# A change to a kernel

A Trainium2 kernel in raw Bass. Each change is traced through the code before it is run; then its result is given, and at the end why.

## The inputs

From the reference program:

~~~python
kernel_name = 'mk_gnn_resnorm_d4_gnn_r16_9fa0d0'
~~~

The reference program's inputs, by name, type and shape:

~~~text
x: float32 [6250, 64]
src: int32 [206250]
dst: int32 [206250]
edge_attr_64: float32 [206250, 64]
L0_gnn_W: float32 [64, 64]
L0_gnn_b: float32 [64]
L0_gnn_gamma: float32 [64]
L0_gnn_beta: float32 [64]
L1_gnn_Kv2v: float32 [4, 64, 64]
L1_gnn_Ke2v: float32 [4, 64, 64]
L1_gnn_Vv2v: float32 [4, 64, 64]
L1_gnn_Ve2v: float32 [4, 64, 64]
L1_gnn_Wu: float32 [4, 128, 128]
L1_gnn_bu: float32 [4, 128]
L1_gnn_ln_g: float32 [4, 128]
L1_gnn_ln_b: float32 [4, 128]
L1_gnn_Wm: float32 [4, 128, 64]
L1_gnn_bm: float32 [4, 64]
L1_gnn_mln_g: float32 [4, 64]
L1_gnn_mln_b: float32 [4, 64]
L1_gnn_Wc: float32 [256, 64]
L1_gnn_bc: float32 [64]
L1_gnn_bn_g: float32 [64]
L1_gnn_bn_b: float32 [64]
L2_gnn_W: float32 [64, 64]
L2_gnn_b: float32 [64]
L3_gnn_beta: float32 [1]
~~~

## The kernel

This version passes the check below. Parts that the changes do not touch are left out, as marked.

~~~python
from contextlib import ExitStack
import concourse.bass as bass
from concourse import mybir
F32 = mybir.dt.float32
BF16 = mybir.dt.bfloat16
I32 = mybir.dt.int32
ALU = mybir.AluOpType
ACT = mybir.ActivationFunctionType
AX = mybir.AxisListType.X
DVE = mybir.EngineType.DVE
PE = mybir.EngineType.PE
P = 128
N = 6250
E = 206250
D = 64
H = 4
G = 4
U = 4
T = -(-E // (P * U * G)) * U * G
NG = T // G
NBK = NG // U
NC = -(-N // P)
NP = NC * P
WIN = P
NW = NP + G * WIN
RUN = 256
RUNS = T * P // RUN
EDGES = NC + 1
PART = 10
NB = 7
BC = NC // NB
ROW1 = D + H * D
PAIR = D + 2 * H * D
SUM3 = D + 1
EPS = 1e-5
EPS1 = 128 * EPS
EPS_NORM = 1e-12
NBLK = -(-NP // 512)
TC = [min(P, T - i) for i in range(0, T, P)]
S = 8
R = T // S
SU = 4
KEY = 13
DUP = 256.0
DD = 7
CH_N = 392
GRP = 4 * CH_N
HALF = 2 * GRP
SLOTS = 4
NU = -(-NC // 2)
W_N = 448
WIDE = 2 * W_N
NQ = NP // WIDE
ASLOTS = 4
XB = 4
BIG = 1.0e30
ARENA = 26112
MAGIC = float(0x5F3759DF)
assert NBK % 2 == 1 and NC == NB * BC and EDGES % PART == 0
assert T == S * R and R % SU == 2 and NP == 2 * HALF and NP == NQ * WIDE and N + S <= NP and N < 1 << KEY
def steps(eng, body, n, first, last=0, u=U, spare=0):
    for g in range(first):
        body(g, g // u, g % u, False)
    with eng.Fori(first // u, (n - spare) // u) as k:
        for s in range(u):
            body(u * k + s, k, s, True)
    for g in range(n - spare, n + last):
        body(g, g // u, g % u, False)
def after(eng, semaphore, value):
    if not isinstance(value, int) or value > 0:
        eng.wait_ge(semaphore, value)
def gnn(nc, a, out):
    ctx = ExitStack()
    with ctx:
        def sb(name, shape, dt=F32):
            return ctx.enter_context(nc.sbuf_tensor(name, shape, dt))
        def sem(name):
            return ctx.enter_context(nc.semaphore(name))
        def dram(name, shape, dt=F32):
            return nc.dram_tensor(name, shape, dt, kind="Internal").ap()
# ... lines 81 to 88 left out
        acc = sb("acc", [P, 2, NW])
# ... lines 90 to 143 left out
        def view(words, shape, parts=(0, P), dt=F32):
            at = arena[parts[0]:parts[1], top[0]:top[0] + words]
            top[0] += words
            at = at if dt == F32 else at.bitcast(dt)
            if len(shape) > 1:
                names = "abcde"[:len(shape)]
                at = at.rearrange(f"p ({' '.join(names)}) -> p {' '.join(names)}",
                                  **dict(zip(names, shape)))
            return at
# ... lines 153 to 189 left out
        both = arena[:, 0:NP]
# ... lines 191 to 194 left out
        nh_t = view(NP, [NP])
        shift_b = view(NP // 2, [NP // 2]).bitcast(BF16)
        nh_b = view(NU * P, [NU, P])
        far_w = [arena[:, top[0] + i * WIDE:top[0] + (i + 1) * WIDE].bitcast(BF16).rearrange(
            "p (a n) -> p a n", a=2) for i in range(2)]
        expo = [view(WIDE, [2, W_N]) for _ in range(XB)]
        den_e, den_o = view(WIDE, [WIDE]), view(WIDE, [WIDE])
        nh_two = arena[:, top[0] - 6 * WIDE:top[0] - 6 * WIDE + 2 * NC * D].rearrange("p (c a d) -> p c a d", a=2, d=D)
        top[0] = ARENA - ASLOTS * 2 * WIDE
        assert nh_two.shape[0] == P and 2 * NC * D <= ARENA - ASLOTS * 2 * WIDE - (NP + NP // 2 + NU * P)
        blk_a = [view(2 * WIDE, [2, WIDE]) for _ in range(ASLOTS)]
        top[0] = 2 * G * WIN
        pair = [view(G * PAIR, [G, PAIR]) for _ in range(U)]
# ... lines 208 to 223 left out
        psum = ctx.enter_context(nc.psum_tensor("psum", [P, 8, 512], F32))
# ... lines 225 to 257 left out
            def __init__(self, tag, slots):
                self.blk_in = [sem(f"blk_in{tag}_{i}") for i in range(slots)]
                self.used = sem(f"blk_used{tag}")
                self.sums = sem(f"half_sums{tag}")
                self.taken = sem(f"half_taken{tag}")
# ... lines 263 to 266 left out
        m_peak = sem("m_peak")
        x_in = [sem(f"adj_x_in{i}") for i in range(ASLOTS)]
        x_dots = sem("x_dots")
        x_exp = sem("x_exp")
        x_prob = sem("x_prob")
        x_used = sem("x_used")
        x_even = sem("x_den_even")
        x_odd = sem("x_den_odd")
        x_merged = sem("x_merged")
        x_sums = sem("x_sums")
        x_taken = sem("x_taken")
        idx_ready = sem("idx_ready1")
        dst_ready = sem("dst_ready1")
        kv_in = [sem(f"kv_in{s}") for s in range(U)]
# ... lines 281 to 292 left out
        chain1 = sem("chain1")
# ... lines 294 to 299 left out
        gm_ready = sem("gm_ready")
        o_done = sem("o_done")
        o_taken = sem("o_taken")
        chain2 = sem("chain2")
        sums1 = sem("sums1")
        added1 = sem("added1")
        y_affine = sem("y_affine")
        msg_ready = sem("msg_ready")
        CH = 15
        C2 = 1
        block = ctx.enter_context(nc.Block())
        loads = [
            (dst_t[:, :], a["dst_t"]),
# ... lines 313 to 322 left out
        ALL_IN = 16 * len(loads)
# ... lines 324 to 334 left out
        def bases(engine, tiles):
            _, regs = nc.values_load_multi_w_load_instructions(
                tiles, engines=(engine,), min_val=0, max_val=N,
                skip_runtime_bounds_check_because="destinations are nodes")
            return regs
        def stream_heads(engine):
            return [bases(engine, dst_t[0:1, j * R:j * R + 1])[0] for j in range(1, S)]
        key_runs = key_lin.rearrange("(j r e) -> r j e", j=S, r=R)
        def strided(t):
            return t.rearrange("p (j r) -> p j r", j=S)
        def sides(u):
            return range(min(2, NC - 2 * u))
        def rows_of(side):
            return slice(side * D, (side + 1) * D)
        def span(q, i):
            return slice(q * WIDE + i * W_N, q * WIDE + (i + 1) * W_N)
        def halves_of(half, i):
            return slice(half * HALF + i * CH_N, half * HALF + (i + 1) * CH_N)
        def group_bases(engine, g):
            first = dst_t[0:1, bass.ds(g * G, U * G)].rearrange("p (u t) -> p u t", t=G)[:, :, 0]
            return bases(engine, first)
        def block_offsets(engine, g):
            _, regs = nc.values_load_multi_w_load_instructions(
                offs[0:1, bass.ds(g * G, U * G)], engines=(engine,), min_val=0, max_val=(G - 1) * WIN,
                skip_runtime_bounds_check_because="every node has an edge, so a tile begins at most a window on")
            return regs
        @block.vector
        def _(dve):
            V = nc.vector
            def link(ins, mark=None):
                vcount[0] += 1
                ins.then_inc(dve_step, 1)
                dve.wait_ge(dve_step, vcount[0])
                if mark:
                    marks[mark] = vcount[0]
            def act_done(name):
                dve.wait_ge(act_step, act_number[name])
            def wide(v):
                return v.unsqueeze(2).to_broadcast([P, NC, D])
            def rows_norm(dst, src, spare, name):
                total, mean = small[:, 0:NC], dn[:, :]
                link(V.tensor_reduce(total, src, AX, ALU.add))
                link(V.tensor_scalar(mean, total, 1.0 / D, None, ALU.mult))
                link(V.tensor_tensor(src, src, wide(mean), ALU.subtract))
                link(V.tensor_tensor(spare, src, src, ALU.mult))
                link(V.tensor_reduce(total, spare, AX, ALU.add))
                link(V.tensor_scalar(total, total, 1.0 / D, EPS, ALU.mult, ALU.add), mark=name)
                act_done(name)
                link(V.reciprocal(mean, total))
                link(V.tensor_tensor(dst, src, wide(mean), ALU.mult), mark=name + "_out")
            def bn_vectors(name, gamma, beta, src):
                sizes = [(i, min(512, N - i)) for i in range(0, N, 512)]
                for j, (i, n) in enumerate(sizes):
                    link(V.bn_stats(bn_out[0:D, j, :], src[:, i:i + n]))
                mean, var = small[0:D, 50:51], small[0:D, 51:52]
                scale, shift_ = small[0:D, 54:55], small[0:D, 56:57]
                link(V.bn_aggr(small[0:D, 50:52], bn_out[0:D, 0:len(sizes), :].rearrange("p a b -> p (a b)")))
                link(V.tensor_scalar(var, var, EPS, None, ALU.add), mark=name)
                act_done(name)
                link(V.reciprocal(small[0:D, 53:54], var))
                link(V.tensor_tensor(scale, small[0:D, 53:54], gamma, ALU.mult))
                link(V.tensor_tensor(small[0:D, 55:56], scale, mean, ALU.mult))
                link(V.tensor_tensor(shift_, beta, small[0:D, 55:56], ALU.subtract), mark=name + "_vec")
                return scale, shift_
            def evict(name, *ops):
                for b in range(NB):
                    dve.wait_ge(pe_batch, pe_number[name, b])
                    for op in ops:
                        link(op(slice(b * BC, (b + 1) * BC), node_ps[b % 2]), mark=f"{name}{b}")
            def spaced(ps, n):
                return ps[:, 0:BC * P].rearrange("p (c d) -> p c d", c=BC)[:, :, 0:n]
            def one_hot(dst, g):
                return V.tensor_tensor(
                    dst, rel[:, bass.ds(g * G, G)].unsqueeze(2).to_broadcast([P, G, WIN]),
                    iota_f[:, :].unsqueeze(1).to_broadcast([P, G, WIN]), ALU.is_equal)
# ... lines 410 to 423 left out
            def count(values, n, c, counts):
                vcount[0] += 1
                V.tensor_scalar(below[c % PART][:, 0:n], values, node_f[:, c:c + 1], 0.0, ALU.is_le, ALU.add,
                                accum_out=counts[:, c:c + 1]).then_inc(dve_step, 1)
# ... lines 428 to 494 left out
            def hot(g, k, s):
                after(dve, hot_kept[s % 2], 16 * (2 * k + s // 2))
                one_hot(hot_out[s % 2], g).then_inc(hot_made, 1)
# ... lines 498 to 523 left out
            for z in range(2):
                dve.wait_ge(hot_kept[z], 16 * (NG // 2))
                dve.wait_ge(keys_kept[z], 16 * (NG // 2))
            def take_halves(d, to):
                for half in range(2):
                    for i in range(8):
                        dve.wait_ge(d.sums, 16 * half + 8 + i + 1)
                        link(V.tensor_copy(to[:, halves_of(half, i)], psum[:, i, 0:CH_N]))
                        dve.sem_inc(d.taken, 1)
            def add_heads(at_, mark):
                for j, head in enumerate(stream_heads(DVE)):
                    own = at_[:, bass.ds(head, 1)]
                    link(V.tensor_tensor(own, own, at_[:, N + 1 + j:N + 2 + j], ALU.add), mark=mark)
            take_halves(dense0, both)
            add_heads(both, "heads0")
            for half in range(2):
                dve.wait_ge(pe_batch, pe_number["fold0", half])
                own = acc[0:D, 0, half * HALF:(half + 1) * HALF].rearrange("p (i n) -> p i n", n=CH_N)
                link(V.tensor_tensor(own, own, psum[0:D, :, 0:CH_N], ALU.add), mark=f"fold0{half}")
# ... lines 543 to 563 left out
            Q = G * H
            def halves(p):
                return p.rearrange("p t (a n) -> p t a n", a=2)
            def product(k, s):
                z = s % 2
                dve.wait_ge(kv_in[s], 64 * (k + 1))
                dve.wait_ge(keys_in[s], 16 * (k + 1))
                dve.wait_ge(q_in[z], 64 * (2 * k + s // 2 + 1))
                V.tensor_tensor(halves(pair[s][:, :, D:PAIR]), halves(pair[s][:, :, D:PAIR]),
                                q[z].unsqueeze(2).to_broadcast([P, G, 2, H * D]), ALU.mult).then_inc(products, 1)
            held = []
            def sweep1(i, k, s, inside):
                now = [inside or 0 <= i - lag < NG for lag in range(5)]
                z, odd = s % 2, (s + 1) % 2
                if now[4] and s == 0:
                    held[:] = group_bases(DVE, i - 4)
                def stats(t):
                    for h in range(H):
                        V.bn_stats(st[:, t * H + h, :], halves(pair[s][:, :, D:PAIR])[:, t, :, h * D:(h + 1) * D]
                                   ).then_inc(stats1, 1)
                def gate_m(h):
                    dve.wait_ge(m_done, H * (i - 1) + h + 1)
                    dve.wait_ge(gated, H * (i - 1) + h + 1)
                    V.scalar_tensor_tensor(gm[odd][:, h, :, :].rearrange("p t n -> p (t n)"),
                                           psum[:, 4 + h % 2, :], cols[:, 0, h:h + 1],
                                           gate[:, h % 2, :], ALU.add, ALU.mult).then_inc(gm_ready, 1)
                def add():
                    dve.wait_ge(sums1, 2 * (i - 3))
                    after(dve, added1, i - 4)
                    own = acc[:, :, bass.ds(held[s], G * WIN)]
                    V.tensor_tensor(own, own, psum[:, 0:2, :], ALU.add).then_inc(added1, 1)
                if now[0]:
                    after(dve, chain1, i * CH)
                    dve.wait_ge(products, i + 1)
                    stats(0)
                    stats(1)
                if now[1]:
# ... lines 601 to 612 left out
                def small_step(ins):
                    ins.then_inc(chain1, 1)
                    n[0] += 1
                def settle():
                    dve.wait_ge(chain1, i * CH + n[0])
                if now[0]:
                    dve.wait_ge(stats1, Q * (i + 1))
# ... lines 620 to 654 left out
                    product(k + (s + 1) // U, (s + 1) % U)
                if now[3]:
                    V.tensor_tensor(y[odd], o_sb[odd], root[:, Q:2 * Q].unsqueeze(2).to_broadcast([P, Q, D]),
                                    ALU.mult).then_inc(chain2, 1)
                if now[1]:
                    gate_m(3)
                if now[4]:
                    add()
            product(0, 0)
            steps(dve, sweep1, NG, 8, 4, spare=U)
            dve.wait_ge(added1, NG)
            act_done(f"fm{NBLK - 1}")
            dve.wait_ge(xn_in, 16)
            scale, shift_ = bn_vectors("bn1", vecs[:, 4:5], vecs[:, 5:6], fm)
            link(V.tensor_scalar(fm, fm, scale, shift_, ALU.mult, ALU.add))
            link(V.scalar_tensor_tensor(fm, fm, 0.01, fm, ALU.mult, ALU.max), mark="y1_f")
            evict("y1_n", lambda c, ps: V.tensor_tensor(xa[:, c, :], spaced(ps, D), xn[:, c, :], ALU.add))
            link(V.tensor_tensor(xa, xa, xn, ALU.add))
# ... lines 673 to 707 left out
            for n in range(NU * NQ):
# ... lines 709 to 713 left out
                V.tensor_tensor(own, own, psum[:, 4 * b:4 * b + 4, 0:W_N].rearrange("p (i a) n -> p a i n", a=2)[:, 0:z],
                                ALU.max).then_inc(m_peak, 1)
            dve.wait_ge(m_peak, NU * NQ)
            link(V.tensor_tensor(peak, peak, acc[:, 1, 0:NP], ALU.max))
            for j, head in enumerate(heads):
# ... lines 719 to 734 left out
            def prob(n):
                m, i = n // 2, n % 2
                z = len(sides(m % NU))
                if i == 0:
                    dve.wait_ge(x_in[m % ASLOTS], 16 * (m // ASLOTS + 1))
                dve.wait_ge(x_exp, n + 1)
                own = expo[n % XB][:, 0:z, :]
                V.scalar_tensor_tensor(own, own, BIG, blk_a[m % ASLOTS][:, 0:z, i * W_N:(i + 1) * W_N],
                                       ALU.min, ALU.mult).then_inc(x_prob, 1)
            def sum_odd(n):
                m, i = n // 2, n % 2
                u, w = m % NU, m // NU
                if 2 * u + 1 == NC:
                    dve.wait_ge(x_odd, n)
                    dve.sem_inc(x_odd, 1)
                else:
                    dve.wait_ge(x_prob, n + 1)
                    own, new = den_o[:, i * W_N:(i + 1) * W_N], expo[n % XB][:, 1, :]
                    if u == 0:
                        after(dve, x_merged, w)
                        V.tensor_copy(own, new).then_inc(x_odd, 1)
                    else:
                        dve.wait_ge(x_odd, n - 1)
                        V.tensor_tensor(own, own, new, ALU.add).then_inc(x_odd, 1)
                if u == NU - 1 and i == 1:
                    dve.wait_ge(x_odd, n + 1)
                    dve.wait_ge(x_even, n + 1)
                    V.tensor_tensor(acc[:, 1, w * WIDE:(w + 1) * WIDE], den_e, den_o, ALU.add).then_inc(x_merged, 1)
            last = 2 * NU * NQ
            for n in range(last):
                prob(n)
                if n >= 1:
                    sum_odd(n - 1)
            sum_odd(last - 1)
            dve.wait_ge(x_taken, NQ)
            dve.wait_ge(x_merged, NQ)
            add_heads(acc[:, 1, 0:NP], "den3")
            add_heads(acc[:, 0, 0:NP], "heads3")
            for b in range(NB):
                dve.wait_ge(pe_batch, pe_number["y3_n", b])
# ... lines 775 to 783 left out
        def _(act):
            A = nc.scalar
            def dve_done(mark):
                act.wait_ge(dve_step, marks[mark])
            def root(mark, v):
                dve_done(mark)
                A.activation(v, v, ACT.Sqrt).then_inc(act_step, 1)
            root("deg", dn[:, :])
            dve_done("dinv")
            A.dma_start(dinv_flat.rearrange("(p c) -> p c", c=NC), dn[:, :]).then_inc(dinv_out, 16)
            act.wait_ge(dinv_out, 16)
            A.dma_start(dinv_cols, dinv_flat.rearrange("(o n) -> o n", o=1).to_broadcast([D, NP])).then_inc(dinv_in, 16)
            dve_done("bm_parts")
# ... lines 797 to 802 left out
            A.dma_start(key_lin[full:T * P].rearrange("(t e) -> t e", e=P), turned[0:TC[-1], T // P, :]).then_inc(lin_out, 16)
            act.wait_ge(lin_out, 32)
            for r in range(2):
                A.dma_start(key_rows[r], key_runs[r:r + 1].to_broadcast([P, S, P])).then_inc(rows_in[r], 16)
            def keys_out(g, k, s, inside):
                z = s % 2
                after(act, keys_kept[z], 16 * (2 * k + s // 2))
                for j in range(2):
                    act.wait_ge(keys0_done, 2 * g + j + 1)
                    A.activation(keys0[z][:, 2 * j * H * D:2 * (j + 1) * H * D], psum[:, 2 + 2 * z + j, :],
                                 ACT.Copy).then_inc(keys0_out, 1)
            steps(act, keys_out, NG, U)
            root("bn0", small[0:D, 51:52])
            dve_done("bn0_vec")
            A.activation(fm, fm, ACT.Relu, bias=small[0:D, 56:57], scale=small[0:D, 54:55]).then_inc(act_step, 1)
            root("ln0", small[:, 0:NC])
            dve_done("sweep1")
            def sweep1(i, k, s, inside):
                now = [inside or 0 <= i - lag < NG for lag in range(3)]
                z, odd = s % 2, (s + 1) % 2
                def norm(g, slot, z, h):
                    after(act, alpha_t, H * g + h - 1)
                    for t in range(G):
                        at_ = pair[slot][:, t, D:PAIR].rearrange("p (a n) -> p a n", a=2)[:, :, h * D:(h + 1) * D]
                        to = normal[h % 2][:, t, :].rearrange("p (a d) -> p a d", a=2)
                        n = t * H + h
                        A.activation(to, at_, ACT.Identity, bias=shift[z][:, n:n + 1],
                                     scale=rstd[z][:, n:n + 1]).then_inc(normed, 1)
                def sigmoid(h):
                    act.wait_ge(alpha_t, H * (i - 1) + h + 1)
                    after(act, gm_ready, H * (i - 1) + h - 1)
                    A.activation(gate[:, h % 2, :], psum[:, 2 + h % 2, :], ACT.Sigmoid,
                                 bias=cols[:, 2, h:h + 1], scale=cols[:, 1, h:h + 1]).then_inc(gated, 1)
                def take_o(j):
                    act.wait_ge(o_done, 2 * (i - 2) + j + 1)
                    pair = slice(2 * j * H, 2 * (j + 1) * H)
                    ps = psum[:, 6, :].rearrange("p (q d) -> p q d", d=D)
                    A.activation(o_sq[z][:, pair, 0:D], ps, ACT.Square, scale=(P / D) ** 0.5)
                    A.activation(o_sb[z][:, pair, :], ps, ACT.Copy).then_inc(o_taken, 1)
                if now[1]:
                    norm(i - 1, (s + 3) % U, odd, 1)
                    sigmoid(0)
                    norm(i - 1, (s + 3) % U, odd, 2)
                if now[0]:
                    act.wait_ge(xt_turned, i + 1)
                    after(act, m_done, H * (i - 3))
                    A.activation(xt[s][0:D].rearrange("p t n -> p (t n)"), psum[0:D, 7, :],
                                 ACT.Copy).then_inc(xt_ready, 1)
                if now[1]:
                    sigmoid(1)
                    norm(i - 1, (s + 3) % U, odd, 3)
                    sigmoid(2)
                if now[2]:
                    after(act, chain2, C2 * (i - 3))
                    take_o(0)
                if now[1]:
                    sigmoid(3)
                if now[0]:
                    act.wait_ge(chain1, CH * (i + 1))
                    norm(i, s, z, 0)
                if now[2]:
                    take_o(1)
            steps(act, sweep1, NG, 4, 2)
            for i in range(NBLK):
                act.wait_ge(pe_batch, pe_number["wc", i])
                n = min(512, NP - 512 * i)
                A.activation(fm[:, 512 * i:512 * i + n], psum[0:D, i % 4, 0:n], ACT.Identity,
                             bias=vecs[:, 3:4]).then_inc(act_step, 1)
            root("bn1", small[0:D, 51:52])
            root("ln1", small[:, 0:NC])
# ... lines 873 to 875 left out
            for n in range(NU * NQ):
                z = len(sides(n // NQ))
                act.wait_ge(m_in[n % ASLOTS], 16 * (n // ASLOTS + 1))
                after(act, m_dots, n - 1)
                A.activation(far_w[n % 2][:, 0:z, :], blk_a[n % ASLOTS][:, 0:z, :], ACT.Relu, bias=one_col[:, 0:1],
                             scale=-1.0).then_inc(m_far, 1)
            def take(w):
                act.wait_ge(x_sums, 4 * (w + 1))
                A.activation(acc[:, 0, w * WIDE:(w + 1) * WIDE].rearrange("p (i n) -> p i n", i=2), psum[:, 6:8, 0:W_N],
                             ACT.Copy).then_inc(x_taken, 1)
            act.wait_ge(shift_in, 32)
            for n in range(2 * NU * NQ):
                z, b = len(sides(n // 2 % NU)), n % 3
                act.wait_ge(x_dots, n + 1)
                after(act, x_used, n - XB + 1)
                after(act, x_even, n - XB + 1)
                after(act, x_odd, n - XB + 1)
                A.activation(expo[n % XB][:, 0:z, :], psum[:, 2 * b:2 * b + z, 0:W_N], ACT.Exp).then_inc(x_exp, 1)
                if n % (2 * NU) == 1 and n > 2 * NU:
                    take(n // (2 * NU) - 1)
            take(NQ - 1)
            root("ln3", small[:, 0:NC])
        @block.tensor
        def _(pe):
            M = nc.tensor
            def dve_done(mark):
                pe.wait_ge(dve_step, marks[mark])
            def node_pass(name, op):
                for b in range(NB):
                    if b >= 2:
                        dve_done(f"{name}{b - 2}")
                    for j in range(BC):
                        last = op(b * BC + j, node_ps[b % 2], j)
                    last.then_inc(pe_batch, 1)
            def to_nodes(src, n):
                return lambda c, ps, j: M.transpose(ps[:, j * P:j * P + n], src[0:n, c, :], ident[0:n, 0:n])
            def to_features(src):
                return lambda c, ps, j: M.transpose(ps[0:D, j * P:(j + 1) * P], src[:, c, :], ident[:, :])
            def times(w, n):
                return lambda c, ps, j: M.matmul(ps[:, j * n:(j + 1) * n], fm_c[:, c, :], w, start=True, stop=True)
# ... lines 916 to 929 left out
            for c, n in enumerate(TC):
                if c >= 4:
                    dve_done(f"key_turn{c - 4}")
                M.transpose(psum[0:n, 4 + c % 4, 0:P], key_t[:, c * P:c * P + n], ident[:, :]).then_inc(pe_batch, 1)
            def keys(g, k, s, inside):
                z = s % 2
                pe.wait_ge(edge0_in[z], 16 * (2 * k + s // 2 + 1))
                for j in range(2):
                    after(pe, keys0_out, 2 * (g - 2) + j + 1)
                    for t in range(2):
                        last = M.matmul(psum[:, 2 + 2 * z + j, t * H * D:(t + 1) * H * D],
                                        edge0[z][:, 2 * j + t, :], ke[D:P, :], start=True, stop=True)
                    last.then_inc(keys0_done, 1)
            dve_done(f"key_turn{len(TC) - 1}")
            steps(pe, keys, NG, U)
            pe.wait_ge(keys0_out, 2 * NG)
            def dense(d):
                for half in range(2):
                    for u in range(NU):
                        for piece in range(2):
# ... lines 950 to 964 left out
                            else:
                                pe.wait_ge(d.sums, 16 * half + 8 * (u - NU + 2) + 4 * (piece + 1))
                                pe.sem_inc(d.used, 1)
            dense(dense0)
# ... lines 969 to 983 left out
            def sweep1(i, k, s, inside):
# ... lines 985 to 989 left out
                def turn_x():
                    pe.wait_ge(kv_in[s], 64 * (k + 1))
                    after(pe, xt_ready, i)
                    pe.sem_inc(turn_go, 1)
                    for t in range(G):
                        last = M.transpose(psum[0:D, 7, t * P:(t + 1) * P], pair[s][:, t, 0:D], ident[:, :])
                    last.then_inc(xt_turned, 1)
                def turn(h):
                    pe.wait_ge(normed, G * (H * (i - 1) + h + 1))
                    after(pe, gated, H * (i - 1) + h - 1)
                    for t in range(G):
                        last = M.transpose(psum[:, 2 + h % 2, t * P:(t + 1) * P],
                                           normal[h % 2][:, t, :], ident[:, :])
                    last.then_inc(alpha_t, 1)
                def m_u(h):
                    pe.wait_ge(xt_ready, i)
                    pe.wait_ge(ea_in[prev], 16 * ((i - 1) // U + 1) if isinstance(i, int) else 16 * (k + (s + 3) // U))
                    after(pe, gm_ready, H * (i - 1) + h - 1)
                    M.matmul(psum[:, 4 + h % 2, :], wvu[:, h, :], xt[prev].rearrange("p t n -> p (t n)"),
                             start=True, stop=True).then_inc(m_done, 1)
                def o_pair(j):
                    after(pe, o_taken, 2 * (i - 2) + j)
                    M.matmul(psum[:, 6, :], ones3[:, :], bm_parts[:, :], start=True, stop=False)
                    pe.wait_ge(gm_ready, H * (i - 1))
                    for t in range(2):
                        at_ = t * H * D
                        for h in range(H):
                            last = M.matmul(psum[:, 6, at_ + h * D:at_ + (h + 1) * D], gm[z][:, h, 2 * j + t, :],
                                            wm[:, h, :], start=False, stop=t * H + h == 2 * H - 1)
                    last.then_inc(o_done, 1)
                def clear_sums():
                    after(pe, added1, i - 4)
                    for half in range(2):
                        M.matmul(psum[:, half, :], zero_row[0:1, :], zero_row[0:1, 0:1].to_broadcast([1, G * WIN]),
                                 start=True, stop=False)
                def sums(j):
                    pe.wait_ge(hot_in[z], 16 * (2 * (k - 1) + s // 2 + 1))
                    pe.wait_ge(msg_ready, i - 3)
                    for t in (2 * j, 2 * j + 1):
                        for half in range(2):
                            last = M.matmul(psum[:, half, bass.ds(held[G * s + t], WIN)],
                                            msg[z][:, t * H + 2 * half:t * H + 2 * half + 2, :].rearrange("p h d -> p (h d)"),
                                            onehot[z][:, t, :], start=False, stop=t == G - 1)
                    last.then_inc(sums1, 1)
                if now[0]:
                    turn_x()
# ... lines 1036 to 1052 left out
                if now[2]:
                    o_pair(1)
                if now[4]:
                    sums(1)
            held = []
            steps(pe, sweep1, NG, 8, 4)
            pe.wait_ge(added1, NG)
            for i in range(NBLK):
                n = min(512, NP - 512 * i)
                if i >= 4:
                    pe.wait_ge(act_step, act_number[f"fm{i - 4}"])
                for j in range(2):
                    last = M.matmul(psum[0:D, i % 4, 0:n], wc[:, j, :], acc[:, j, 512 * i:512 * i + n],
                                    start=j == 0, stop=j == 1)
# ... lines 1067 to 1076 left out
            def folded(c, ps, j):
                return M.matmul(ps[:, j * P:j * P + D], acc_c[:, c, :], fold[:, :], start=True, stop=True)
            def folded_den(c, ps, j):
                folded(c, ps, j)
                return M.matmul(ps[:, j * P + D:j * P + SUM3], den_c[:, c, :], one_col[:, :], start=True, stop=True)
# ... lines 1082 to 1086 left out
            def dots(u, at_, bank, alone):
                for side in sides(u):
                    last = M.matmul(psum[:, bank + side, 0:W_N], nh_b[rows_of(side), u, :], nh_t[rows_of(side), at_],
                                    start=True, stop=alone)
                return last
# ... lines 1092 to 1112 left out
            def scores(n):
                m, i, b = n // 2, n % 2, n % 3
                u, w = m % NU, m // NU
                after(pe, x_exp, n - 2)
                dots(u, span(w, i), 2 * b, False)
                for side in sides(u):
                    last = M.matmul(psum[:, 2 * b + side, 0:W_N], ones_b[rows_of(side), :], shift_b[rows_of(side), span(w, i)],
                                    start=False, stop=True)
                last.then_inc(x_dots, 1)
# ... lines 1122 to 1149 left out
        def _(pool):
            K = nc.gpsimd
# ... lines 1152 to 1163 left out
            def gather(dst, table, idx, landed):
                pool.sem_inc(gather_go, 1)
                for t in range(G):
                    K.indirect_dma_start(out=dst[:, t, :], out_offset=None, in_=table,
                                         in_offset=bass.IndirectOffsetOnAxis(ap=idx[:, t:t + 1], axis=0)
                                         ).then_inc(landed, 16)
            def next_block(blk, r, landed, copied):
                for s in range(U):
                    after(pool, landed[s], 64 * (blk - 1))
                K.tensor_copy(idx_blk[r][:, :], src_t[:, bass.ds(blk * U * G, U * G)]).then_inc(copied, 1)
            def blocks(body, landed, copied, first=1):
                def pair_of(kk, inside):
                    for r in range(2):
                        blk = 2 * kk + r
                        pool.wait_ge(copied, blk + 1)
                        for s in range(U):
                            if s == U // 2 and (inside or blk + 1 < NBK):
                                next_block(blk + 1, (r + 1) % 2, landed, copied)
                            body(blk * U + s, s, idx_blk[r][:, s * G:(s + 1) * G])
                        if not inside and blk + 1 == NBK:
                            break
                next_block(0, 0, landed, copied)
                for kk in range(first):
                    pair_of(kk, False)
                with pool.Fori(first, NBK // 2) as kk:
                    pair_of(kk, True)
                pair_of(NBK // 2, False)
            def put(r, k, s, inside):
                pool.wait_ge(cells_ready, r + 1)
                for j in range(S):
                    q = j // (S // 2)
                    if j % (S // 2) == 0:
                        after(pool, put_done[q], 16 * (S // 2) * r)
                        pool.sem_inc(put_go, 1)
                    K.indirect_dma_start(out=adj, out_offset=bass.IndirectOffsetOnAxis(ap=put_idx[s][:, j:j + 1], axis=0),
                                         in_=put_val[s][:, j:j + 1], in_offset=None, compute_op=ALU.add
                                         ).then_inc(put_done[q], 16)
                pool.sem_inc(reused, 1)
            pool.wait_ge(filled, 16 * 2 * NC)
            steps(pool, put, R, SU, u=SU, spare=2)
            pool.wait_ge(dve_step, marks["sweep1"])
            def affine(g, z):
                y4 = y[z].rearrange("p (t h) d -> p t (h d)", t=G)
                pool.wait_ge(chain2, C2 * (g + 1))
                K.tensor_tensor(y4, y4, mg[:, :].unsqueeze(1).to_broadcast([P, G, H * D]),
                                ALU.mult).then_inc(y_affine, 1)
                pool.wait_ge(y_affine, 2 * g + 1)
                K.tensor_tensor(y4, y4, mb[:, :].unsqueeze(1).to_broadcast([P, G, H * D]),
                                ALU.add).then_inc(y_affine, 1)
            Q = G * H
            def sweep1(g, s, idx):
                z = s % 2
                after(pool, q_in[z], 64 * (g // 2) if isinstance(g, int) else (g - z) * 32)
                K.tensor_copy(idx_dst[z][:, :], dst_t[:, bass.ds(g * G, G)]).then_inc(dst_ready, 1)
                after(pool, normed, Q * (g - 3))
                after(pool, xt_turned, g - 3)
                gather(pair[s][:, :, 0:ROW1], table1, idx, kv_in[s])
                pool.wait_ge(dst_ready, g + 1)
                after(pool, products, g - 1)
                gather(q[z], table1q, idx_dst[z], q_in[z])
                if not isinstance(g, int) or g >= 5:
                    affine(g - 5, 1 - z)
            blocks(sweep1, kv_in, idx_ready, 2)
            for g in range(NG, NG + 5):
                affine(g - 5, (g - 5) % 2)
            for n in range(2 * NU * NQ):
                m, i = n // 2, n % 2
                u, w = m % NU, m // NU
                pool.wait_ge(x_prob, n + 1)
                own, new = den_e[:, i * W_N:(i + 1) * W_N], expo[n % XB][:, 0, :]
                if u == 0:
                    after(pool, x_merged, w)
                    K.tensor_copy(own, new).then_inc(x_even, 1)
                else:
                    pool.wait_ge(x_even, n - 1)
                    K.tensor_tensor(own, own, new, ALU.add).then_inc(x_even, 1)
        @block.sync
        def _(sp):
            def dve_done(mark):
                sp.wait_ge(dve_step, marks[mark])
            for dst, src in loads:
                sp.dma_start(dst, src).then_inc(s_load, 16)
# ... lines 1246 to 1250 left out
            for c in range(NC):
                for half in range(2):
                    sp.dma_start(adj_rows[:, c, half * HALF:(half + 1) * HALF], zeros).then_inc(filled, 16)
            dve_done("deg")
            def whole_group(kept, g):
                if isinstance(g, int):
                    return kept[g, :, :]
                return kept[bass.ds(g, 1), :, :].rearrange("o p n -> (o p) n")
            def keep(g, k, s, inside):
                z = s % 2
                after(sp, keys0_done, 2 * (g - 1))
                sp.dma_start(edge0[z].rearrange("p t n -> p (t n)"), a["edge_t"][:, bass.ds(g * G * P, G * P)]
                             ).then_inc(edge0_in[z], 16)
                if inside or g >= 1:
                    send(g - 1, 1 - z)
            def send(g, z):
                sp.wait_ge(hot_made, g + 1)
                sp.dma_start(whole_group(kept_hot, g), hot_out[z].rearrange("p t w -> p (t w)")
                             ).then_inc(hot_kept[z], 16)
                sp.wait_ge(keys0_out, 2 * (g + 1))
                sp.dma_start(whole_group(kept_keys, g), keys0[z]).then_inc(keys_kept[z], 16)
            def key_tiles(r, k, s, inside):
                if inside or r >= 2:
                    sp.wait_ge(dedup, DD * (r - 2) + 1)
                    sp.dma_start(key_rows[s % 2], key_runs[bass.ds(r, 1)].to_broadcast([P, S, P])
                                 ).then_inc(rows_in[s % 2], 16)
                keep(2 * r, 2 * k + s // 2, 2 * (s % 2), inside)
                keep(2 * r + 1, 2 * k + s // 2, 2 * (s % 2) + 1, True)
            steps(sp, key_tiles, R, SU, u=SU, spare=2)
            send(NG - 1, 1)
            def pair_rows(u, at_):
                return adj_rows[:, 2 * u:2 * u + len(sides(u)), at_]
            def blocks_in(d):
                for half in range(2):
                    for u in range(NU):
                        for piece in range(2):
                            n = (half * NU + u) * 2 + piece
                            after(sp, d.used, n - SLOTS + 1)
                            at_ = half * HALF + piece * GRP
                            sp.dma_start(blk[n % SLOTS][:, 0:len(sides(u)), :], pair_rows(u, slice(at_, at_ + GRP))
                                         ).then_inc(d.blk_in[n % SLOTS], 16)
            for z in range(2):
                sp.wait_ge(hot_kept[z], 16 * (NG // 2))
                sp.wait_ge(keys_kept[z], 16 * (NG // 2))
            sp.wait_ge(dedup, DD * R)
            for q in range(2):
# ... lines 1297 to 1306 left out
            Q = G * H
            def edges(g, k, s, inside):
                if inside or g >= 6:
                    z = s % 2
# ... lines 1311 to 1313 left out
                if inside or g < NG:
                    after(sp, normed, Q * (g - 3))
                    sp.dma_start(pair[s][:, :, ROW1:PAIR], whole_group(kept_keys, g).rearrange("p (t n) -> p t n", t=G)
                                 ).then_inc(keys_in[s], 16)
                    after(sp, m_done, H * (g - 3))
                    sp.dma_start(xt[s][D:P].rearrange("p t n -> p (t n)"),
                                 a["edge_t"][:, bass.ds(g * G * P, G * P)]).then_inc(ea_in[s], 16)
            steps(sp, edges, NG, 8, 6)
            sp.wait_ge(added1, NG)
            sp.dma_start(xn, table1.rearrange("(p c) d -> p c d", c=NC)[:, :, 0:D]).then_inc(xn_in, 16)
            dve_done("y1_f")
            blocks_in(dense2)
            def block_a(u, q, slot, landed):
                sp.dma_start(blk_a[slot][:, 0:len(sides(u)), :], pair_rows(u, slice(q * WIDE, (q + 1) * WIDE))
                             ).then_inc(landed[slot], 16)
            sp.wait_ge(dense2.used, 4 * NU)
            for n in range(NU * NQ):
                after(sp, m_far, n - ASLOTS + 1)
                block_a(n // NQ, n % NQ, n % ASLOTS, m_in)
            sp.wait_ge(m_far, NU * NQ)
            for m in range(ASLOTS):
                block_a(m % NU, m // NU, m, x_in)
# ... lines 1336 to 1341 left out
            for m in range(ASLOTS, NU * NQ):
                sp.wait_ge(x_prob, 2 * (m - ASLOTS + 1))
                block_a(m % NU, m // NU, m % ASLOTS, x_in)
            dve_done("ln3_out")
# ... lines 1346 to 1350 left out
def kernel(**inputs):
# ... lines 1352 to 1356 left out
    def get(name):
        return np.asarray(inputs[name])
    def c(v):
        return np.ascontiguousarray(v)
# ... lines 1361 to 1383 left out
    aps = {n: nc.dram_tensor("in_" + n, v.shape, mybir.dt.from_np(v.dtype), kind="ExternalInput").ap()
           for n, v in arrays.items()}
    out = nc.dram_tensor("out", (N, D), F32, kind="ExternalOutput").ap()
# ... lines 1387 to 1390 left out
~~~

## The check

Each version is built for the chip and then run in the instruction-level simulator with its race detector on. The run must end, and the outputs must be finite and agree with the reference within bounds. A version can fail by a data race, a semaphore race, a deadlock, NaN or inf, wrong values, a read of memory that it has not written, or a refusal by the build. The simulator fills memory that was never written with NaN and refuses most reads of bytes that still belong to an earlier tile. The race detector takes semaphore waits and drains, with what follows from them, as order. Queue order serves between TensorE's matmuls and transposes, except in the row-tile case below; on another engine it does not order a compute instruction's write after an earlier compute instruction's read, whatever the distance. It also counts as data races, when nothing orders them, two engines on one PSUM bank and 32-partition quadrant, reads included; two matmuls from different row tiles of one tiling mode into one bank and quadrant; and two Pool instructions in which different Q7 cores both read or both write the same 16 partitions, the cores being counted from each operand's start partition. A wait on an engine's compute instruction covers its earlier compute instructions. Most reads of SBUF or PSUM bytes last written under another tensor's name are refused, padding included.

## Change 1, to the kernel above

~~~diff
--- before.py
+++ after.py
@@ -9,6 +9,7 @@
 AX = mybir.AxisListType.X
 DVE = mybir.EngineType.DVE
 PE = mybir.EngineType.PE
+ACTE = mybir.EngineType.Activation
 P = 128
 N = 6250
 E = 206250
@@ -198,7 +199,7 @@
         far_w = [arena[:, top[0] + i * WIDE:top[0] + (i + 1) * WIDE].bitcast(BF16).rearrange(
             "p (a n) -> p a n", a=2) for i in range(2)]
         expo = [view(WIDE, [2, W_N]) for _ in range(XB)]
-        den_e, den_o = view(WIDE, [WIDE]), view(WIDE, [WIDE])
+        den = view(2 * WIDE, [2, WIDE])
         nh_two = arena[:, top[0] - 6 * WIDE:top[0] - 6 * WIDE + 2 * NC * D].rearrange("p (c a d) -> p c a d", a=2, d=D)
         top[0] = ARENA - ASLOTS * 2 * WIDE
         assert nh_two.shape[0] == P and 2 * NC * D <= ARENA - ASLOTS * 2 * WIDE - (NP + NP // 2 + NU * P)
@@ -270,8 +271,7 @@
         x_exp = sem("x_exp")
         x_prob = sem("x_prob")
         x_used = sem("x_used")
-        x_even = sem("x_den_even")
-        x_odd = sem("x_den_odd")
+        x_den = sem("x_den")
         x_merged = sem("x_merged")
         x_sums = sem("x_sums")
         x_taken = sem("x_taken")
@@ -571,12 +571,9 @@
                 dve.wait_ge(q_in[z], 64 * (2 * k + s // 2 + 1))
                 V.tensor_tensor(halves(pair[s][:, :, D:PAIR]), halves(pair[s][:, :, D:PAIR]),
                                 q[z].unsqueeze(2).to_broadcast([P, G, 2, H * D]), ALU.mult).then_inc(products, 1)
-            held = []
             def sweep1(i, k, s, inside):
                 now = [inside or 0 <= i - lag < NG for lag in range(5)]
                 z, odd = s % 2, (s + 1) % 2
-                if now[4] and s == 0:
-                    held[:] = group_bases(DVE, i - 4)
                 def stats(t):
                     for h in range(H):
                         V.bn_stats(st[:, t * H + h, :], halves(pair[s][:, :, D:PAIR])[:, t, :, h * D:(h + 1) * D]
@@ -587,11 +584,6 @@
                     V.scalar_tensor_tensor(gm[odd][:, h, :, :].rearrange("p t n -> p (t n)"),
                                            psum[:, 4 + h % 2, :], cols[:, 0, h:h + 1],
                                            gate[:, h % 2, :], ALU.add, ALU.mult).then_inc(gm_ready, 1)
-                def add():
-                    dve.wait_ge(sums1, 2 * (i - 3))
-                    after(dve, added1, i - 4)
-                    own = acc[:, :, bass.ds(held[s], G * WIN)]
-                    V.tensor_tensor(own, own, psum[:, 0:2, :], ALU.add).then_inc(added1, 1)
                 if now[0]:
                     after(dve, chain1, i * CH)
                     dve.wait_ge(products, i + 1)
@@ -658,11 +650,9 @@
                                     ALU.mult).then_inc(chain2, 1)
                 if now[1]:
                     gate_m(3)
-                if now[4]:
-                    add()
             product(0, 0)
             steps(dve, sweep1, NG, 8, 4, spare=U)
-            dve.wait_ge(added1, NG)
+            dve.wait_ge(added1, 3 * NG)
             act_done(f"fm{NBLK - 1}")
             dve.wait_ge(xn_in, 16)
             scale, shift_ = bn_vectors("bn1", vecs[:, 4:5], vecs[:, 5:6], fm)
@@ -741,31 +731,28 @@
                 own = expo[n % XB][:, 0:z, :]
                 V.scalar_tensor_tensor(own, own, BIG, blk_a[m % ASLOTS][:, 0:z, i * W_N:(i + 1) * W_N],
                                        ALU.min, ALU.mult).then_inc(x_prob, 1)
-            def sum_odd(n):
+            def add_weights(n):
                 m, i = n // 2, n % 2
                 u, w = m % NU, m // NU
-                if 2 * u + 1 == NC:
-                    dve.wait_ge(x_odd, n)
-                    dve.sem_inc(x_odd, 1)
+                z = len(sides(u))
+                dve.wait_ge(x_prob, n + 1)
+                own, new = den[:, 0:z, i * W_N:(i + 1) * W_N], expo[n % XB][:, 0:z, :]
+                if u == 0:
+                    after(dve, x_merged, w)
+                    V.tensor_copy(own, new).then_inc(x_den, 1)
                 else:
-                    dve.wait_ge(x_prob, n + 1)
-                    own, new = den_o[:, i * W_N:(i + 1) * W_N], expo[n % XB][:, 1, :]
-                    if u == 0:
-                        after(dve, x_merged, w)
-                        V.tensor_copy(own, new).then_inc(x_odd, 1)
-                    else:
-                        dve.wait_ge(x_odd, n - 1)
-                        V.tensor_tensor(own, own, new, ALU.add).then_inc(x_odd, 1)
+                    dve.wait_ge(x_den, n - 1)
+                    V.tensor_tensor(own, own, new, ALU.add).then_inc(x_den, 1)
                 if u == NU - 1 and i == 1:
-                    dve.wait_ge(x_odd, n + 1)
-                    dve.wait_ge(x_even, n + 1)
-                    V.tensor_tensor(acc[:, 1, w * WIDE:(w + 1) * WIDE], den_e, den_o, ALU.add).then_inc(x_merged, 1)
+                    dve.wait_ge(x_den, n + 1)
+                    V.tensor_tensor(acc[:, 1, w * WIDE:(w + 1) * WIDE], den[:, 0, :], den[:, 1, :], ALU.add
+                                    ).then_inc(x_merged, 1)
             last = 2 * NU * NQ
             for n in range(last):
                 prob(n)
                 if n >= 1:
-                    sum_odd(n - 1)
-            sum_odd(last - 1)
+                    add_weights(n - 1)
+            add_weights(last - 1)
             dve.wait_ge(x_taken, NQ)
             dve.wait_ge(x_merged, NQ)
             add_heads(acc[:, 1, 0:NP], "den3")
@@ -818,8 +805,10 @@
             root("ln0", small[:, 0:NC])
             dve_done("sweep1")
             def sweep1(i, k, s, inside):
-                now = [inside or 0 <= i - lag < NG for lag in range(3)]
+                now = [inside or 0 <= i - lag < NG for lag in range(5)]
                 z, odd = s % 2, (s + 1) % 2
+                if now[4] and s == 0:
+                    held[:] = group_bases(ACTE, i - 4)
                 def norm(g, slot, z, h):
                     after(act, alpha_t, H * g + h - 1)
                     for t in range(G):
@@ -862,7 +851,16 @@
                     norm(i, s, z, 0)
                 if now[2]:
                     take_o(1)
-            steps(act, sweep1, NG, 4, 2)
+                if now[4]:
+                    act.wait_ge(sums1, 2 * (i - 3))
+                    after(act, added1, 3 * (i - 4))
+                    for half in range(2):
+                        own = acc[:, half, bass.ds(held[s], 1)]
+                        A.activation(own, psum[:, half, 0:1], ACT.Identity, bias=own).then_inc(added1, 1)
+                    A.activation(acc[:, :, 1:NW][:, :, bass.ds(held[s], G * WIN - 1)], psum[:, 0:2, 1:G * WIN],
+                                 ACT.Copy).then_inc(added1, 1)
+            held = []
+            steps(act, sweep1, NG, 8, 4)
             for i in range(NBLK):
                 act.wait_ge(pe_batch, pe_number["wc", i])
                 n = min(512, NP - 512 * i)
@@ -888,8 +886,7 @@
                 z, b = len(sides(n // 2 % NU)), n % 3
                 act.wait_ge(x_dots, n + 1)
                 after(act, x_used, n - XB + 1)
-                after(act, x_even, n - XB + 1)
-                after(act, x_odd, n - XB + 1)
+                after(act, x_den, n - XB + 1)
                 A.activation(expo[n % XB][:, 0:z, :], psum[:, 2 * b:2 * b + z, 0:W_N], ACT.Exp).then_inc(x_exp, 1)
                 if n % (2 * NU) == 1 and n > 2 * NU:
                     take(n // (2 * NU) - 1)
@@ -1018,7 +1015,7 @@
                                             wm[:, h, :], start=False, stop=t * H + h == 2 * H - 1)
                     last.then_inc(o_done, 1)
                 def clear_sums():
-                    after(pe, added1, i - 4)
+                    after(pe, added1, 3 * (i - 4))
                     for half in range(2):
                         M.matmul(psum[:, half, :], zero_row[0:1, :], zero_row[0:1, 0:1].to_broadcast([1, G * WIN]),
                                  start=True, stop=False)
@@ -1056,7 +1053,7 @@
                     sums(1)
             held = []
             steps(pe, sweep1, NG, 8, 4)
-            pe.wait_ge(added1, NG)
+            pe.wait_ge(added1, 3 * NG)
             for i in range(NBLK):
                 n = min(512, NP - 512 * i)
                 if i >= 4:
@@ -1226,17 +1223,6 @@
             blocks(sweep1, kv_in, idx_ready, 2)
             for g in range(NG, NG + 5):
                 affine(g - 5, (g - 5) % 2)
-            for n in range(2 * NU * NQ):
-                m, i = n // 2, n % 2
-                u, w = m % NU, m // NU
-                pool.wait_ge(x_prob, n + 1)
-                own, new = den_e[:, i * W_N:(i + 1) * W_N], expo[n % XB][:, 0, :]
-                if u == 0:
-                    after(pool, x_merged, w)
-                    K.tensor_copy(own, new).then_inc(x_even, 1)
-                else:
-                    pool.wait_ge(x_even, n - 1)
-                    K.tensor_tensor(own, own, new, ALU.add).then_inc(x_even, 1)
         @block.sync
         def _(sp):
             def dve_done(mark):
@@ -1319,7 +1305,8 @@
                     sp.dma_start(xt[s][D:P].rearrange("p t n -> p (t n)"),
                                  a["edge_t"][:, bass.ds(g * G * P, G * P)]).then_inc(ea_in[s], 16)
             steps(sp, edges, NG, 8, 6)
-            sp.wait_ge(added1, NG)
+            sp.wait_ge(added1, 3 * NG)
+            sp.wait_ge(chain1, CH * (NG + 4))
             sp.dma_start(xn, table1.rearrange("(p c) d -> p c d", c=NC)[:, :, 0:D]).then_inc(xn_in, 16)
             dve_done("y1_f")
             blocks_in(dense2)
~~~

### Trace

**Step 1. The hunks.**
1. `ACTE` names the Activation engine type.
2. `den_e, den_o` become `den`, shape [P, 2, 896], the same 1792 words.
3. `x_even`, `x_odd` become `x_den`.
4. VectorE `sweep1` loses `held` and `add()`; its final wait becomes `added1 >= 3 * NG`.
5. `sum_odd` becomes `add_weights`, both sides summed on VectorE.
6. ScalarE `sweep1` gains `held` registers and the eviction of PSUM banks 0, 1 into `acc`, with three increments of `added1` per group; `steps(act, sweep1, NG, 8, 4)`.
7. The Exp loop waits on `x_den`.
8. TensorE waits on `added1` are tripled.
9. The Pool `den_e` loop is removed.
10. SP waits for `added1 >= 3 * NG`, then `chain1 >= CH * (NG + 4)`.

**Step 2. Constants.** E / (128·16) = 100.7, rounded up to 101, so T = 1616 and NG = 404, NBK = 101 (odd, as asserted). NC = 49, NP = 6272, NW = 6784, NU = 25, NQ = 7, CH = 15.

**Step 3. ScalarE loop shape.** `steps(act, sweep1, 404, 8, 4)` runs i = 0..7 statically, `Fori(2, 101)` gives i = 8..403, and the tail is 404..407. `now[4]` holds for i = 4..407, which is 404 groups. `held` is loaded at s = 0 for i = 4, 8, ..., 404; at i = 404 it reads `dst_t` columns 1600..1615, inside T. Tail trips 406 and 407 have `now[0..2]` false and run only the eviction. `added1` ends at 3·404 = 1212.

**Step 4. `added1` and `sums1`.** Can PSUM banks 0, 1 be cleared under the reader?
- i = 4: ScalarE waits `sums1 >= 2`, skips `added1` (0), and increments to 3.
- i = 5: `clear_sums` waits `added1 >= 3`; ScalarE waits `sums1 >= 4`, `added1 >= 3`.
- i = 407: waits `sums1 >= 808`, `added1 >= 1209`; ends at 1212.

TensorE clears only after all three reads of the earlier group, and ScalarE reads only after both `sums(j)`. All increments come from ScalarE. The final waits of 1212 on VectorE, TensorE and SP are reachable. The overlapping windows of consecutive groups in `acc` are ordered by `after(act, added1, 3 * (i - 4))`. The three activations of one trip write column `held[s]` of half 0, of half 1, and columns beyond it, all disjoint.

**Step 5. A cycle between ScalarE and TensorE?** ScalarE trip i ends waiting for `sums(1)` of TensorE trip i. In the printed lines that trip needs `normed`, `gated`, `o_taken >= 2 * (i - 2) + 1` from ScalarE trip i, all issued before the eviction (`take_o(0)` gives the last), and `msg_ready >= i - 3` from older groups. TensorE trip i + 1 needs `added1` from ScalarE trip i. The placement of the middle calls in TensorE `sweep1` is left out. The printed lines close no cycle.

**Step 6. Values of the eviction.** The add becomes a copy for columns 1..511 of the window. A group holds 512 edges sorted by destination (the passing code's window argument), so the only node shared with the earlier group is `held[s]`. The earlier group's copy wrote that column when its window covers it; columns it zeroed beyond its last node are rewritten later. If the base does not move, column 0 accumulates again through `bias=own`. The first group's column depends on the earlier clearing of `acc`, which the old add needed too; that line is left out. The last window ends at most at 6250 + 512 = 6762 < 6784. The bias is an SBUF pointer at a register offset; whether the builder accepts that for ScalarE, the Trainium skill does not say.

**Step 7. `add_weights`.** `den` occupies the same words, so `nh_two` keeps its address. For n = 0, 1 (u = 0, z = 2) both rows are copied; n = 2 waits `x_den >= 1` for the write of n = 0. At u = 24, z = 1, only row 0 is added, and `x_den` still rises once per n. The merge at n = 49 waits `x_den >= 50`; the copy at n = 50 waits `x_merged >= 1`. Exp at n waits `x_den >= n - 3`, the last VectorE reader of slot n % 4; `add_weights(n - 4)` needs only `prob(n - 3)`, which needs `x_exp >= n - 2`, already issued. The removed Pool waits on `x_prob`, `x_merged`, `x_even` are all replaced here.

**Step 8. The new SP wait.** It asks for `chain1 >= 15 · 408 = 6120`. How far does `chain1` count? Its printed increment is `small_step`, in VectorE `sweep1`, which runs 408 trips. The printed waits fix the counting: `after(dve, chain1, i * CH)` under `now[0]`, `settle()` at `i * CH + n[0]`, and ScalarE `act.wait_ge(chain1, CH * (i + 1))` under `now[0]`. So trips 0..403 each give exactly 15, including trip 0, where `now[1..4]` are all false. At trip 0 the only live stage is `now[0]`, and ScalarE needs 15 there, so in trip 0 all 15 come with stage 0 or unconditionally. The calls of `small_step` are in lines 620 to 654, left out.

**Step 9. Trips 404..407.** Here `now[0]` is false. The printed line after `settle` is `if now[0]: dve.wait_ge(stats1, Q * (i + 1))`, which opens the chain on statistics that exist only for i < 404. A chain tied to that block stops at 15 · 404 = 6060, 60 short of 6120. Against that stands `root[:, Q:2 * Q]` under `now[3]`: `root` holds two sets of Q columns side by side, and `MAGIC` suggests one inverse-root chain serving stage 0 (columns 0:Q) and stage 3 (columns Q:2Q). The `y` product carries no printed wait and uses `root` in trips 3..406, so the chain must still run in trips 404..406 when `now[0]` is false. `small_step` and `settle` are defined outside any `if`, with offsets `i * CH` in every trip. This corrects the reading above: the chain is not confined to stage 0, and it reaches at least 15 · 407 = 6105.

**Step 10. Trip 407.** Only `now[4]` holds. If the chain is unconditional it gives 6120 and the wait is met; if it is guarded by `now[0] or now[3]`, it stops at 6105 and SP never loads `xn`. The guard is unprinted. The trip still exists in `steps(dve, sweep1, NG, 8, 4, spare=U)`.

**Step 11. Orders lost with `add()`.** Earlier, `added1 >= NG` came from VectorE's last instruction and covered its whole sweep for SP and TensorE. For SP, the `xn` load may alias sweep buffers; the `chain1` wait restores cover of VectorE through trip 407. ScalarE's last eviction follows `sums1 >= 808`, which follows `msg_ready`, itself downstream of `affine` and `chain2` of group 403, VectorE's `y` product at trip 406. TensorE's `wc` matmuls into banks 0..3 therefore follow the last `gate_m` and all ScalarE PSUM reads.

**Step 12. Weighing.** No printed line shows a race, a wrong count or a wrong value. The open points are the final value of `chain1` (deadlock if below 6120) and the register-offset bias and register loads on ScalarE (refusal). The riskiest new access is the ScalarE read of banks 0, 1 with the in-place update of `acc`, closed by `act.wait_ge(sums1, 2 * (i - 3))`, `after(act, added1, 3 * (i - 4))` and `after(pe, added1, 3 * (i - 4))`. The forecast is a pass, with a refusal or a deadlock as the alternatives.

Verdict before the run: it passes the check (chance of passing: 57 in 100).

### Result

The version passed the check. It also gave the right result on a Trainium2 chip.

## Why change 1 passed

A near version failed with a data race:

~~~text
PsumBankConflict: PSUM bank conflict (core 0): DVE READ(psum) and the earlier Activation READ(psum) both use PSUM bank 0, partitions 0-31, and nothing orders them: the earlier instruction is Activation instruction #926 and engine DVE is only synchronized with Activation instructions through #919.
Prior Instruction I-6312 : ACT Activation out=[dt.float32@acc_set:R[Activation_tmp_6310][[13568, 128], [6784, 2], [1, 511]]] in=[dt.float32@psum_set+1:[[4096, 128], [512, 2], [1, 511]], 0, 1, 0] func=ActivationFunctionType.Copy  update:S[added1]++1
[cut]
~~~

From that version to this one (the hunks that bear on the fault; 5 others are left out):

~~~diff
--- before.py
+++ after.py
@@ -589,10 +585,4 @@
                                            psum[:, 4 + h % 2, :], cols[:, 0, h:h + 1],
                                            gate[:, h % 2, :], ALU.add, ALU.mult).then_inc(gm_ready, 1)
-                def carry():
-                    dve.wait_ge(sums1, 2 * (i - 3))
-                    after(dve, added1, i - 4)
-                    after(dve, carried, i - 4)
-                    own = acc[:, :, bass.ds(held[s], 1)]
-                    V.tensor_tensor(own, own, psum[:, 0:2, 0:1], ALU.add).then_inc(carried, 1)
                 if now[0]:
                     after(dve, chain1, i * CH)
@@ -867,5 +854,8 @@
                 if now[4]:
                     act.wait_ge(sums1, 2 * (i - 3))
-                    after(act, added1, i - 4)
+                    after(act, added1, 3 * (i - 4))
+                    for half in range(2):
+                        own = acc[:, half, bass.ds(held[s], 1)]
+                        A.activation(own, psum[:, half, 0:1], ACT.Identity, bias=own).then_inc(added1, 1)
                     A.activation(acc[:, :, 1:NW][:, :, bass.ds(held[s], G * WIN - 1)], psum[:, 0:2, 1:G * WIN],
                                  ACT.Copy).then_inc(added1, 1)
@@ -1026,6 +1016,5 @@
                     last.then_inc(o_done, 1)
                 def clear_sums():
-                    after(pe, added1, i - 4)
-                    after(pe, carried, i - 4)
+                    after(pe, added1, 3 * (i - 4))
                     for half in range(2):
                         M.matmul(psum[:, half, :], zero_row[0:1, :], zero_row[0:1, 0:1].to_broadcast([1, G * WIN]),
~~~

The most exposed place is the eviction of PSUM banks 0 and 1 in `sweep1`. It has two parts: an add of column 0 into `acc` at `held[s]`, and a copy of columns 1 to 511.

In the near version the parts sat on two engines. `carry()` on VectorE read `psum[:, 0:2, 0:1]` after `sums1 >= 2 * (i - 3)` and `added1 >= i - 4`, which covers only the previous group's copy. ScalarE read `psum[:, 0:2, 1:G * WIN]` on the same `sums1` value. The message names I-6312, that Copy, against a DVE read of bank 0, partitions 0-31; the DVE read is likely `carry()`. The deciding rule comes from the check and from the Trainium skill, page "PSUM — Partial Sum Buffer": two engines on one bank and quadrant collide, reads and disjoint columns included. The message agrees.

Here `A.activation(own, psum[:, half, 0:1], ACT.Identity, bias=own)` puts the add on ScalarE, leaving one reader in the sweep. The original kernel also had one, VectorE's `add()`. `after(act, added1, 3 * (i - 4))` orders the in-place add behind the previous window's copy. `after(pe, added1, 3 * (i - 4))` holds `clear_sums` behind all three reads, and the final waits reach 3 · 404 = 1212.

The trace in hindsight. Step 4 decided it: `sums1` and the tripled `added1` order every access of banks 0 and 1. It never asked whether a second engine reads those banks, the fault of the near version. Step 9's phrase "defined outside any `if`" is true, but it covers only the definitions of `small_step` and `settle`; their calls are in left-out lines, so "it reaches at least" 6105 was an inference, not a reading. Steps 5, 6, 8 and 10 also rested on left-out lines. The result settles the open doubts: `chain1` reaches 15 · 408 = 6120, the build accepts the register-offset bias and `group_bases(ACTE, i - 4)`, and copying columns 1 to 511 gives right values.

To carry over. When a PSUM eviction is moved or split between ScalarE and VectorE, list every engine that reads each bank and quadrant between two matmul groups; disjoint columns do not separate two readers. When the number of increments per trip changes, recount every wait on that semaphore.
